# A change to a kernel

A Trainium2 kernel in Tile. Each change is traced through the code before it is run; then its result is given, and at the end why.

## The inputs

From the reference program:

~~~python
kernel_name = 'mk_conv_seq_d2_conv_nchw96_679cf8'
~~~

The reference program's inputs, by name, type and shape:

~~~text
x: float32 [32, 96, 56, 56]
L0_conv_conv_w: float32 [96, 1, 7, 7]
L0_conv_conv_b: float32 [96]
L0_conv_ln_g: float32 [96]
L0_conv_ln_b: float32 [96]
L0_conv_w1: float32 [96, 384]
L0_conv_b1: float32 [384]
L0_conv_w2: float32 [384, 96]
L0_conv_b2: float32 [96]
L0_conv_layer_scale: float32 [96, 1, 1]
L1_conv_conv_w: float32 [96, 1, 5, 5]
L1_conv_conv_b: float32 [96]
L1_conv_x_proj_w: float32 [14, 96]
L1_conv_dt_w: float32 [96, 6]
L1_conv_dt_b: float32 [96]
L1_conv_A_logs: float32 [96, 4]
L1_conv_Ds: float32 [96]
~~~

## The kernel

This version passes the check below.

~~~python
from contextlib import ExitStack
import concourse.bass as bass
import concourse.tile as tile
from concourse import mybir
from concourse._compat import with_exitstack
from concourse.masks import make_identity
F32 = mybir.dt.float32
AF = mybir.ActivationFunctionType
ALU = mybir.AluOpType
PSUM = bass.MemoryType.PSUM
DRAM = bass.MemoryType.DRAM
B, C, H, W = 32, 96, 56, 56
B2, BI = 2, 16
ROWS = B2 * H
COLS = BI * W
HALF = COLS // 2
L = H * W
F = 4 * C
N, R = 4, 6
K1, K2 = 7, 5
WP = 128
W2 = W // 2
MP = 64
P1, P2 = (K1 + 1) // 2, (K2 + 1) // 2
CH = 784
NI = 4
NCH = L // CH
BK = CH // 2
LN_EPS = 1e-5
EPS = 1e-9
RB = 4
CB = 32
DG = C // 3
NG = 3
@with_exitstack
def convnext_then_scan_kernel(
    ctx: ExitStack,
    tc: tile.TileContext,
    x: bass.AP,
    c1w: bass.AP,
    c1b: bass.AP,
    ln_g: bass.AP,
    ln_b: bass.AP,
    w1: bass.AP,
    b1: bass.AP,
    w2: bass.AP,
    b2: bass.AP,
    ls: bass.AP,
    c2w: bass.AP,
    c2b: bass.AP,
    xp: bass.AP,
    xpT: bass.AP,
    dtwT: bass.AP,
    dtb: bass.AP,
    alog: bass.AP,
    ds: bass.AP,
    out: bass.AP,
):
    nc = tc.nc
    const = ctx.enter_context(tc.tile_pool(name="const", bufs=1))
    dram = ctx.enter_context(tc.tile_pool(name="dram", bufs=1, space=DRAM))
    conv1_d = dram.tile([C, ROWS, COLS], F32, name="conv1_d")
    block_d = dram.tile([C, ROWS, COLS], F32, name="block_d")
    conv2_d = dram.tile([C, H, B * W], F32, name="conv2_d")
    du_d = dram.tile([B * NCH, C, 2 * CH], F32, name="du_d")
    rstd_d = dram.tile([ROWS, COLS], F32, name="rstd_d")
    taps1_d = dram.tile([C, 3 * WP * P1], F32, name="taps1_d")
    taps2_d = dram.tile([C, 3 * WP * P2], F32, name="taps2_d")
    def column(src, n, name):
        t = const.tile([n, 1], F32, name=name)
        nc.sync.dma_start(t, src.rearrange("(p o) -> p o", o=1))
        return t
    def across(src, parts, n, name):
        t = const.tile([parts, n], F32, name=name)
        nc.sync.dma_start(t, src.rearrange("(o n) -> o n", o=1).to_broadcast([parts, n]))
        return t
    ident = const.tile([128, 128], F32, name="ident")
    make_identity(nc, ident)
    eps_t = const.tile([128, 1], F32, name="eps_t")
    nc.gpsimd.memset(eps_t, LN_EPS)
    lift_t = const.tile([128, 2], F32, name="lift_t")
    nc.gpsimd.memset(lift_t[:, 0:1], -EPS)
    nc.gpsimd.memset(lift_t[:, 1:2], EPS)
    c1b_t = across(c1b, ROWS, C, "c1b_t")
    c2b_t = across(c2b, 128, C, "c2b_t")
    g_t = column(ln_g, C, "g_t")
    lnb_t = column(ln_b, C, "lnb_t")
    b2_t = column(b2, C, "b2_t")
    ls_t = column(ls, C, "ls_t")
    ls_b = across(ls, 128, C, "ls_b")
    dtb_t = column(dtb, C, "dtb_t")
    ds_t = column(ds, C, "ds_t")
    w1_t = const.tile([C, F], F32, name="w1_t")
    nc.sync.dma_start(w1_t, w1)
    b1_t = const.tile([128, 3], F32, name="b1_t")
    nc.sync.dma_start(b1_t, b1.rearrange("(f p) -> p f", p=128))
    w2_t = const.tile([128, 3, C], F32, name="w2_t")
    nc.sync.dma_start(w2_t, w2.rearrange("(f p) c -> p f c", p=128))
    xp_t = const.tile([R, C], F32, name="xp_t")
    nc.sync.dma_start(xp_t, xp[:R, :])
    xpT_t = const.tile([C, R + 2 * N], F32, name="xpT_t")
    nc.sync.dma_start(xpT_t, xpT)
    dtwT_t = const.tile([R, C], F32, name="dtwT_t")
    nc.sync.dma_start(dtwT_t, dtwT)
    a_t = const.tile([128, NG], F32, name="a_t")
    for g in range(NG):
        nc.sync.dma_start(
            a_t[:, g : g + 1],
            bass.AP(alog.tensor, alog.offset + g * DG, [[1, DG], [C, N], [1, 1]]),
        )
    w1r_t = const.tile([128, C // CB, F], F32, name="w1r_t")
    b1p_t = const.tile([128, 3], F32, name="b1p_t")
    b2r_t = const.tile([128, C // CB], F32, name="b2r_t")
    wd_t = const.tile([C, C], F32, name="wd_t")
    bcw_t = const.tile([C, 32], F32, name="bcw_t")
    pick_t = const.tile([128, 128], F32, name="pick_t")
    sel_t = const.tile([128, DG], F32, name="sel_t")
    dsm_t = const.tile([C, C], F32, name="dsm_t")
    with tc.tile_pool(name="prep", bufs=1) as prep, tc.tile_pool(
        name="prep_ps", bufs=1, space=PSUM
    ) as prep_ps:
        for taps_d, cw, k, flip in ((taps1_d, c1w, K1, False), (taps2_d, c2w, K2, True)):
            kt = prep.tile([C, k, k], F32, name=f"kt{k}")
            nc.sync.dma_start(kt, cw.rearrange("c (i j) -> c i j", j=k))
            pad = prep.tile([C, 3, WP, (k + 1) // 2], F32, name=f"pad{k}")
            nc.vector.memset(pad, 0.0)
            at = H - 1 - k // 2
            for i in range(3):
                for t in range((k + 1) // 2):
                    j = 2 * t + 1 - i
                    if j not in range(k):
                        continue
                    if flip:
                        for r in range(k):
                            nc.vector.tensor_copy(
                                pad[:, i, at + r, t : t + 1], kt[:, k - 1 - r, j : j + 1]
                            )
                    else:
                        nc.vector.tensor_copy(pad[:, i, at : at + k, t], kt[:, :, j])
            nc.sync.dma_start(taps_d, pad.rearrange("c d p t -> c (d p t)"))
        cen = prep.tile([C, C], F32, name="cen")
        nc.vector.tensor_scalar(cen, ident[:C, :C], -1.0 / C, None, ALU.add)
        w1g = prep.tile([C, F], F32, name="w1g")
        nc.vector.tensor_scalar(w1g, w1_t, g_t, None, ALU.mult)
        ps = prep_ps.tile([C, 512], F32, name="ps_w1")
        nc.tensor.matmul(ps[:, :F], lhsT=cen, rhs=w1g, start=True, stop=True)
        for i in range(RB):
            for d in range(C // CB):
                nc.vector.tensor_copy(
                    w1r_t[CB * i : CB * i + CB, d, :], ps[CB * d : CB * d + CB, :F]
                )
        ps = prep_ps.tile([128, 512], F32, name="ps_b1")
        for f in range(3):
            nc.tensor.matmul(
                ps[:, f : f + 1], lhsT=w1_t[:, f * 128 : (f + 1) * 128], rhs=lnb_t,
                start=True, stop=True,
            )
        nc.vector.tensor_add(b1p_t, ps[:, :3], b1_t)
        for f in range(3):
            nc.vector.tensor_mul(w2_t[:, f, :], w2_t[:, f, :], ls_b)
        b2p_t = prep.tile([C, 1], F32, name="b2p_t")
        nc.vector.tensor_mul(b2p_t, b2_t, ls_t)
        for i in range(RB):
            for d in range(C // CB):
                nc.vector.tensor_copy(
                    b2r_t[CB * i : CB * i + CB, d : d + 1], b2p_t[CB * d : CB * d + CB]
                )
        ps = prep_ps.tile([C, 512], F32, name="ps_wd")
        nc.tensor.matmul(ps[:, :C], lhsT=xp_t, rhs=dtwT_t, start=True, stop=True)
        nc.vector.tensor_copy(wd_t, ps[:, :C])
        nc.vector.memset(bcw_t, 0.0)
        nc.vector.tensor_copy(bcw_t[:, : 2 * N], xpT_t[:, R:])
        nc.vector.memset(pick_t, 0.0)
        for k in range(4):
            rows = slice(32 * k, 32 * k + 2 * N)
            at = 32 * k + (k // 2) * N
            nc.vector.tensor_copy(
                pick_t[rows].rearrange("p (d n) -> p d n", n=N),
                ident[rows, at : at + N].rearrange("p (o n) -> p o n", o=1).to_broadcast(
                    [2 * N, DG, N]
                ),
            )
        nc.vector.tensor_reduce(
            sel_t, ident.rearrange("p (d n) -> p d n", n=N), mybir.AxisListType.X, ALU.add
        )
        nc.vector.tensor_scalar(dsm_t, ident[:C, :C], ds_t, None, ALU.mult)
        nc.scalar.activation(a_t, a_t, AF.Exp)
        nc.vector.tensor_scalar(a_t, a_t, -1.0, None, ALU.mult)
    def toeplitz(taps_d, wt, k, c, m):
        n = (k + 1) // 2
        for s in range(2):
            taps = bass.AP(
                taps_d.tensor, taps_d.offset + (c * 3 + 1 - s) * WP * n,
                [[n, H], [WP * n, 2], [1, m * n]],
            )
            nc.sync.dma_start(wt[MP * s : MP * s + H], taps)
        return wt.rearrange("p o m -> p (o m)").rearrange("p (q t) -> p t q", t=n)
    KR = MP + H
    PQ = HALF
    def two(t):
        return t.rearrange("p (s q) -> p s q", s=2)
    with tc.tile_pool(name="c1", bufs=3) as pool, tc.tile_pool(
        name="c1k", bufs=1
    ) as keep, tc.tile_pool(name="c1_ps", bufs=4, space=PSUM) as psum:
        wts = [keep.tile([128, 2, H * P1], F32, name=f"wt1_{i}") for i in range(3)]
        xqs = [keep.tile([128, B2, BI, W2 + 3], F32, name=f"xq_{i}") for i in range(3)]
        for t in wts + xqs:
            nc.vector.memset(t, 0.0)
        first = keep.tile([ROWS, COLS], F32, name="first")
        acc1 = keep.tile([ROWS, COLS], F32, name="acc1")
        acc2 = keep.tile([ROWS, COLS], F32, name="acc2")
        nc.vector.memset(acc1, 0.0)
        nc.vector.memset(acc2, 0.0)
        def by_row(d, s):
            return d[:, s * PQ : (s + 1) * PQ].rearrange("(j m) q -> m j q", j=B2)
        for c in range(C):
            wv = toeplitz(taps1_d, wts[c % 3], K1, c, H)
            xt = pool.tile([128, COLS], F32, name=f"xt1_{c}", tag="xt")
            for j in range(B2):
                nc.sync.dma_start(xt[MP * j : MP * j + H], x[c, j * H : (j + 1) * H])
            xq = xqs[c % 3]
            for j in range(B2):
                xv = xt[MP * j : MP * j + H].rearrange("p (i r s) -> p s i r", i=BI, s=2)
                if j:
                    nc.vector.tensor_copy(xq[:H, j, :, 2 : W2 + 2], xv[:, 1])
                    nc.scalar.copy(xq[MP:KR, j, :, 1 : W2 + 1], xv[:, 0])
                else:
                    nc.gpsimd.tensor_copy(xq[:H, j, :, 2 : W2 + 2], xv[:, 1])
                    nc.scalar.copy(xq[MP:KR, j, :, 1 : W2 + 1], xv[:, 0])
            ps = psum.tile([ROWS, B2, 512], F32, name=f"ps1_{c}", tag="ps")
            for t in range(P1):
                for j in range(B2):
                    nc.tensor.matmul(
                        ps[:, j, :PQ].rearrange("p (i r) -> p i r", i=BI),
                        lhsT=wv[:KR, t],
                        rhs=xq[:KR, j, :, t : t + W2],
                        start=(t == 0),
                        stop=(t == P1 - 1),
                    )
            ht = first if c == 0 else pool.tile([ROWS, COLS], F32, name=f"ht_{c}", tag="ht")
            nc.scalar.activation(
                two(ht), ps[:, :, :PQ], AF.Identity, bias=c1b_t[:, c : c + 1], scale=1.0
            )
            for s in range(2):
                nc.gpsimd.dma_start(by_row(conv1_d[c], s), two(ht)[s * H : (s + 1) * H])
            if c:
                dt = pool.tile([ROWS, COLS], F32, name=f"dt_{c}", tag="dt")
                nc.vector.tensor_sub(dt, ht, first)
                nc.vector.tensor_add(acc1, acc1, dt)
                nc.scalar.activation(dt, dt, AF.Square)
                nc.vector.tensor_add(acc2, acc2, dt)
        sq = keep.tile([ROWS, COLS], F32, name="sq")
        nc.vector.tensor_mul(sq, acc1, acc1)
        nc.vector.scalar_tensor_tensor(
            acc2, in0=sq, scalar=-1.0 / C, in1=acc2, op0=ALU.mult, op1=ALU.add
        )
        nc.vector.tensor_scalar(acc2, acc2, 1.0 / C, 0.0, ALU.mult, ALU.max)
        nc.scalar.activation(acc2, acc2, AF.Sqrt, bias=eps_t[:ROWS], scale=1.0)
        nc.vector.reciprocal(acc1, acc2)
        for s in range(2):
            nc.sync.dma_start(by_row(rstd_d, s), two(acc1)[s * H : (s + 1) * H])
    with tc.tile_pool(name="mlp", bufs=2) as pool, tc.tile_pool(
        name="mlp_h", bufs=3, space=PSUM
    ) as ps_h, tc.tile_pool(name="mlp_o", bufs=2, space=PSUM) as ps_o:
        pin = tc.keep_in_program_order
        blocks = C // CB
        rts: dict = {}
        hts: dict = {}
        xts: dict = {}
        gts: dict = {}
        ots: dict = {}
        def rows_of(d, row, b):
            return d[CB * b : CB * b + CB, row : row + RB, :].rearrange("c r q -> r c q")
        def load_rows(n):
            row = n * RB
            j, m = divmod(row, H)
            rt = pool.tile([128, COLS], F32, name=f"r_{n}", tag="r", bufs=3)
            rts[n] = rt
            nc.sync.dma_start(
                rt, bass.AP(rstd_d.tensor, rstd_d.offset + row * COLS, [[COLS, RB], [0, CB], [1, COLS]])
            )
            for d in range(blocks):
                ht = pool.tile([128, COLS], F32, name=f"h_{n}_{d}", tag="h", bufs=9)
                nc.sync.dma_start(ht, rows_of(conv1_d, row, d))
                hts[n, d] = ht
                xt = pool.tile([128, COLS], F32, name=f"x_{n}_{d}", tag="x", bufs=9)
                for i in range(RB):
                    nc.sync.dma_start(
                        xt[CB * i : CB * i + CB],
                        x[CB * d : CB * d + CB, j * H + H - 1 - m - i, :],
                    )
                xts[n, d] = xt
        def normalise(n, d):
            pin(nc.vector.tensor_mul(hts[n, d], hts[n, d], rts[n]))
        def hidden(n, s, f):
            phs = [
                ps_h.tile([128, 2, 512], F32, name=f"ph_{n}_{s}_{f}_{a}", tag="ph")
                for a in range(RB // 2)
            ]
            for d in range(blocks):
                for i in range(RB):
                    rows = slice(CB * i, CB * i + CB)
                    pin(nc.tensor.matmul(
                        phs[i // 2][:, i % 2, :HALF],
                        lhsT=w1r_t[rows, d, f * 128 : (f + 1) * 128],
                        rhs=hts[n, d][rows, s * HALF : (s + 1) * HALF],
                        start=(d == 0),
                        stop=(d == blocks - 1),
                        tile_position=(CB * i, 0),
                    ))
            for a, ph in enumerate(phs):
                gt = pool.tile([128, 2, HALF], F32, name=f"g_{n}_{s}_{f}_{a}", tag="g", bufs=15)
                nc.scalar.activation(
                    gt, ph[:, :, :HALF], AF.Gelu, bias=b1p_t[:, f : f + 1], scale=1.0
                )
                gts[n, s, f, a] = gt
        def result(n, s, d):
            po = ps_o.tile([128, 512], F32, name=f"po_{n}_{s}_{d}", tag="po")
            for f in range(3):
                for i in range(RB):
                    pin(nc.tensor.matmul(
                        po[CB * i : CB * i + CB, :HALF],
                        lhsT=w2_t[:, f, CB * d : CB * d + CB],
                        rhs=gts[n, s, f, i // 2][:, i % 2],
                        start=(f == 0),
                        stop=(f == 2),
                        tile_position=(0, CB * i),
                    ))
            if s == 0:
                ots[n, d] = pool.tile([128, COLS], F32, name=f"o_{n}_{d}", tag="o", bufs=5)
            ot = ots[n, d]
            pairs = "p (i r) -> p i r"
            pin(nc.vector.scalar_tensor_tensor(
                two(ot)[:, s].rearrange(pairs, i=BI),
                in0=po[:, :HALF].rearrange(pairs, i=BI),
                scalar=b2r_t[:, d : d + 1],
                in1=xts[n, d].rearrange("p (i r s) -> p s i r", i=BI, s=2)[:, s],
                op0=ALU.add,
                op1=ALU.add,
            ))
            if s == 1:
                nc.gpsimd.dma_start(rows_of(block_d, n * RB, d), ot)
        groups = ROWS // RB
        parts = groups * 2
        load_rows(0)
        load_rows(1)
        for d in range(blocks):
            normalise(0, d)
        for k in range(parts + 1):
            n = k // 2
            if k % 2 == 0 and n + 2 < groups:
                load_rows(n + 2)
            for f in range(3):
                if k < parts:
                    hidden(n, k % 2, f)
                if k:
                    result((k - 1) // 2, (k - 1) % 2, f)
                if k % 2 and n + 1 < groups:
                    normalise(n + 1, f)
    with tc.tile_pool(name="c2", bufs=3) as pool, tc.tile_pool(
        name="c2k", bufs=1
    ) as keep, tc.tile_pool(name="c2_ps", bufs=4, space=PSUM) as psum:
        wts = [keep.tile([128, 2, MP * P2], F32, name=f"wt2_{i}") for i in range(3)]
        xps = [keep.tile([128, B2, PQ], F32, name=f"xp2_{i}") for i in range(3)]
        for t in wts + xps:
            nc.vector.memset(t, 0.0)
        for c in range(C):
            wv = toeplitz(taps2_d, wts[c % 3], K2, c, MP)
            xt = xps[c % 3]
            for s in range(2):
                nc.sync.dma_start(xt[MP * s : MP * s + H], by_row(block_d[c], s))
            ps = psum.tile([128, B2, 512], F32, name=f"ps2_{c}", tag="ps")
            for i, t in enumerate((1, 0, 2)):
                lo, hi = max(0, 1 - t), W2 - max(0, t - 1)
                for j in range(B2):
                    nc.tensor.matmul(
                        ps[:, j, :PQ].rearrange("p (i r) -> p i r", i=BI)[:, :, lo:hi],
                        lhsT=wv[:KR, t],
                        rhs=xt[:KR, j].rearrange("p (i r) -> p i r", i=BI)[
                            :, :, lo + t - 1 : hi + t - 1
                        ],
                        start=(i == 0),
                        stop=(i == 2),
                    )
            st = pool.tile([H, B2, BI, W2, 2], F32, name=f"st_{c}", tag="st")
            for s in range(2):
                rows = slice(MP * s, MP * s + H)
                nc.scalar.activation(
                    st.rearrange("p j i r s -> p s j i r")[:, s],
                    ps[rows, :, :PQ].rearrange("p j (i r) -> p j i r", i=BI),
                    AF.Silu, bias=c2b_t[rows, c : c + 1], scale=1.0,
                )
            nc.gpsimd.dma_start(conv2_d[c], st.rearrange("p j i r s -> p (j i r s)"))
    with tc.tile_pool(name="sc", bufs=2) as pool, tc.tile_pool(
        name="sc_k", bufs=1, space=PSUM
    ) as ps_k, tc.tile_pool(name="sc_ps", bufs=2, space=PSUM) as ps_bc, tc.tile_pool(
        name="sc_y", bufs=1, space=PSUM
    ) as ps_y:
        pin = tc.keep_in_program_order
        pv = ps_k.tile([128, 1024], F32, name="pv")
        nc.vector.memset(pv, 0.0)
        zero = pv[:, 1023:1024].to_broadcast([128, CH])
        run = pv[:, :CH]
        steps = B * NCH
        units = steps * NG
        xts: dict = {}
        dus: dict = {}
        bns: dict = {}
        bts: dict = {}
        cts: dict = {}
        reps: dict = {}
        ready: dict = {}
        done: dict = {}
        pys: dict = {}
        pzs: dict = {}
        pks: dict = {}
        carry_p = pool.tile([128, NI * NG], F32, name="carry_p", bufs=1)
        carry_h = pool.tile([128, NI * NG], F32, name="carry_h", bufs=1)
        def place(k):
            p, i = divmod(k, NI)
            return p // NCH * NI + i, p % NCH
        def load(p):
            b, q = place(p * NI)
            hq = H // NCH
            xt = pool.tile([C, hq, NI * W], F32, name=f"xs_{p}", tag="xs", bufs=3)
            pin(nc.sync.dma_start(
                xt,
                conv2_d[:, q * hq : (q + 1) * hq, b * W : (b + NI) * W],
            ))
            xts[p] = xt
        def tokens(k, s):
            p, i = divmod(k, NI)
            hh = H // NCH // 2
            rows = slice(s * hh, (s + 1) * hh) if s is not None else slice(None)
            return xts[p][:, rows, i * W : (i + 1) * W]
        def half(ps, s):
            return ps[:, s, :BK].rearrange("p (h w) -> p h w", w=W)
        def product(ps, wt, k, start=True, stop=True):
            for s in range(2):
                pin(nc.tensor.matmul(
                    half(ps, s), lhsT=wt, rhs=tokens(k, s), start=start, stop=stop
                ))
        def delta_in(k):
            pzs[k] = ps_bc.tile([128, 2, 512], F32, name=f"pz_{k}", tag="bc")
            product(pzs[k][:C], wd_t, k)
        def delta(k):
            du = pool.tile([C, 2, CH], F32, name=f"du_{k}", tag="du", bufs=5)
            o, z = two(du[:, 0, :]), pzs.pop(k)[:C, :, :BK]
            pin(nc.scalar.activation(o, z, AF.Softplus, bias=dtb_t, scale=1.0))
            dus[k] = du
        def rows_bc(k):
            pn = ps_bc.tile([128, 2, 512], F32, name=f"pn_{k}", tag="bc")
            for i in range(4):
                pin(nc.tensor.matmul(
                    half(pn[32 * i : 32 * i + 32], 0), lhsT=bcw_t, rhs=tokens(k, i % 2),
                    start=True, stop=True, tile_position=(0, 32 * i),
                ))
            bn = pool.tile([128, BK], F32, name=f"bn_{k}", tag="bn", bufs=5)
            pin(nc.scalar.copy(bn, pn[:, 0, :BK]))
            bns[k] = bn
        def delta_x(k):
            d, u = (dus[k][:, i, :].rearrange("p (h w) -> p h w", w=W) for i in range(2))
            pin(nc.gpsimd.tensor_mul(u, d, tokens(k, None)))
            pin(nc.sync.dma_start(du_d[k], dus.pop(k).rearrange("p i t -> p (i t)")))
        def spread_bc_in(k):
            bn = bns.pop(k)
            pk = [ps_bc.tile([128, 2, 512], F32, name=f"pk_{k}_{i}", tag="bc") for i in range(2)]
            for i in range(4):
                rows = slice(32 * i, 32 * i + 2 * N)
                pin(nc.tensor.matmul(
                    pk[i // 2][:, i % 2, :BK], lhsT=pick_t[rows], rhs=bn[rows],
                    start=True, stop=True, tile_position=(32 * i, 0),
                ))
            pks[k] = pk
        def spread_bc(k):
            pk = pks.pop(k)
            bt = pool.tile([128, CH], F32, name=f"bt_{k}", tag="bt", bufs=2)
            ct = pool.tile([128, CH], F32, name=f"ct_{k}", tag="ct", bufs=3)
            pin(nc.scalar.copy(two(bt), pk[0][:, :, :BK]))
            pin(nc.scalar.copy(two(ct), pk[1][:, :, :BK]))
            bts[k], cts[k] = bt, ct
        def spread_du(i):
            k, g = divmod(i, NG)
            rep = pool.tile([128, 2, CH], F32, name=f"rep_{i}", tag="rep", bufs=4)
            du = du_d[k, g * DG : (g + 1) * DG, :]
            src = bass.AP(du.tensor, du.offset, [du.ap[0], [0, N], *du.ap[1:]])
            pin(nc.sync.dma_start(rep.rearrange("p i t -> p (i t)"), src))
            reps[i] = rep
        def decay(i):
            da = pool.tile([128, CH], F32, name=f"da_{i}", tag="da", bufs=5)
            g = i % NG
            pin(nc.scalar.activation(da, reps[i][:, 0, :], AF.Exp, scale=a_t[:, g : g + 1]))
            ready[i] = da
        def clamp(i):
            da = ready[i]
            pin(nc.scalar.activation(da, da, AF.Relu, bias=lift_t[:, 0:1], scale=1.0))
            pin(nc.scalar.activation(da, da, AF.Identity, bias=lift_t[:, 1:2], scale=1.0))
        def drive(i):
            ut = pool.tile([128, CH], F32, name=f"u_{i}", tag="u", bufs=5)
            pin(nc.gpsimd.tensor_mul(ut, reps.pop(i)[:, 1, :], bts[i // NG]))
            ready[i] = ready[i], ut
        def scan(i):
            k, g = divmod(i, NG)
            (b, q), col = place(k), k % NI * NG + g
            da, ut = ready.pop(i)
            pin(nc.vector.tensor_tensor_scan(
                run, da, zero, carry_p[:, col : col + 1] if q else 1.0 / EPS, ALU.mult, ALU.add
            ))
            if q < NCH - 1:
                pin(nc.vector.tensor_copy(carry_p[:, col : col + 1], run[:, CH - 1 : CH]))
            pin(nc.vector.scalar_tensor_tensor(
                run, in0=run, scalar=1.0, in1=ut, op0=ALU.min, op1=ALU.mult
            ))
            ht = pool.tile([128, CH], F32, name=f"hs_{i}", tag="hs", bufs=3)
            pin(nc.vector.tensor_tensor_scan(
                ht, da, run, carry_h[:, col : col + 1] if q else 0.0, ALU.mult, ALU.add
            ))
            done[i] = ht
        def weigh(i):
            k, g = divmod(i, NG)
            q, col = place(k)[1], k % NI * NG + g
            hc = pool.tile([128, CH], F32, name=f"hc_{i}", tag="hc", bufs=3)
            ht = done.pop(i)
            pin(nc.gpsimd.tensor_mul(hc, ht, cts[k]))
            if q < NCH - 1:
                pin(nc.gpsimd.tensor_copy(carry_h[:, col : col + 1], ht[:, CH - 1 : CH]))
            done[i] = hc
        def gather(i):
            k, g = divmod(i, NG)
            if g == 0:
                pys[k] = ps_y.tile([C, 2, 512], F32, name=f"py_{k}", tag="py")
                product(pys[k], dsm_t, k, stop=False)
            hc = done.pop(i)
            for s in range(2):
                pin(nc.tensor.matmul(
                    pys[k][g * DG : (g + 1) * DG, s, :BK], lhsT=sel_t,
                    rhs=hc[:, s * BK : (s + 1) * BK], start=False, stop=True,
                    tile_position=(0, g * DG),
                ))
        def store(k):
            b, q = place(k)
            yt = pool.tile([C, CH], F32, name=f"y_{k}", tag="y")
            pin(nc.scalar.copy(two(yt), pys.pop(k)[:, :, :BK]))
            pin(nc.sync.dma_start(out[b, :, q * CH : (q + 1) * CH], yt))
        def at_step(i, fn):
            if i % NG == 0 and 0 <= i // NG < steps:
                fn(i // NG)
        def at_unit(i, fn):
            if 0 <= i < units:
                fn(i)
        PER = NI * NG
        PC = steps // NI
        for i in range(-10, units + 3):
            p, at = divmod(i + 10, PER)
            first = p * NI
            if at == 9 and p + 2 < PC:
                load(p + 2)
            at_unit(i + 6, spread_du)
            if i >= 2:
                at_step(i - 4, store)
            at_unit(i - 1, weigh)
            if p < PC and at == 0:
                if p == 0:
                    load(0)
                    load(1)
            at_step(i + 4, spread_bc)
            if p < PC and at == 0:
                delta_in(first)
                delta_in(first + 1)
            at_unit(i + 3, decay)
            if p < PC and at == 1:
                delta(first)
                delta(first + 1)
                delta_in(first + 2)
                delta_in(first + 3)
            at_unit(i + 3, clamp)
            if p < PC and at == 1:
                delta(first + 2)
                delta(first + 3)
            if p < PC and 1 <= at <= NI:
                delta_x(first + at - 1)
            if p < PC and 2 <= at <= 3:
                rows_bc(first + 2 * at - 4)
                rows_bc(first + 2 * at - 3)
            at_step(i + 5, spread_bc_in)
            at_unit(i + 3, drive)
            at_unit(i, scan)
            at_unit(i - 1, gather)
def kernel(**inputs):
    import numpy as np
    import concourse.bacc as bacc
    from concourse.bass_utils import run_bass_kernel_spmd
    v = {k: np.asarray(a) for k, a in inputs.items()}
    laid = {
        "x": v["x"].reshape(B2, BI, C, H, W).transpose(2, 0, 3, 1, 4).reshape(C, ROWS, COLS),
        "c1w": v["L0_conv_conv_w"].reshape(C, K1 * K1),
        "c1b": v["L0_conv_conv_b"],
        "ln_g": v["L0_conv_ln_g"],
        "ln_b": v["L0_conv_ln_b"],
        "w1": v["L0_conv_w1"],
        "b1": v["L0_conv_b1"],
        "w2": v["L0_conv_w2"],
        "b2": v["L0_conv_b2"],
        "ls": v["L0_conv_layer_scale"].reshape(C),
        "c2w": v["L1_conv_conv_w"].reshape(C, K2 * K2),
        "c2b": v["L1_conv_conv_b"],
        "xp": v["L1_conv_x_proj_w"],
        "xpT": v["L1_conv_x_proj_w"].T,
        "dtwT": v["L1_conv_dt_w"].T,
        "dtb": v["L1_conv_dt_b"],
        "alog": v["L1_conv_A_logs"].T.reshape(N * C),
        "ds": v["L1_conv_Ds"],
    }
    nc = bacc.Bacc("TRN2", target_bir_lowering=False, num_devices=1)
    arrays, args = {}, []
    for name, a in laid.items():
        a = np.ascontiguousarray(a)
        arrays[f"in_{name}_dram"] = a
        args.append(
            nc.dram_tensor(
                f"in_{name}_dram", a.shape, mybir.dt.from_np(a.dtype), kind="ExternalInput"
            ).ap()
        )
    args.append(nc.dram_tensor("out_0_dram", (B, C, L), F32, kind="ExternalOutput").ap())
    with tile.TileContext(nc) as tc:
        convnext_then_scan_kernel(tc, *args)
    r = run_bass_kernel_spmd(nc, [arrays], core_ids=[0])
    return r.results[0]["out_0_dram"].reshape(B, C, H, W)
~~~

## The check

Each version is built for the chip and then run in the instruction-level simulator with its race detector on. The run must end, and the outputs must be finite and agree with the reference within bounds. A version can fail by a data race, a semaphore race, a deadlock, NaN or inf, wrong values, a read of memory that it has not written, or a refusal by the build. The simulator fills memory that was never written with NaN and refuses most reads of bytes that still belong to an earlier tile. Tile gives a tile its slot at its first write; tiles of one tag take their slots in the order in which the code first writes them, while other ready work may be reordered; a deadlock over slots is found when the kernel is built.

## Change 1, to the kernel above

~~~diff
--- before.py
+++ after.py
@@ -22,10 +22,11 @@
 W2 = W // 2
 MP = 64
 P1, P2 = (K1 + 1) // 2, (K2 + 1) // 2
-CH = 784
-NI = 4
+CH = 1568
+NI = 2
 NCH = L // CH
-BK = CH // 2
+HT = CH // 2
+BK = HT // 2
 LN_EPS = 1e-5
 EPS = 1e-9
 RB = 4
@@ -62,7 +63,7 @@
     conv1_d = dram.tile([C, ROWS, COLS], F32, name="conv1_d")
     block_d = dram.tile([C, ROWS, COLS], F32, name="block_d")
     conv2_d = dram.tile([C, H, B * W], F32, name="conv2_d")
-    du_d = dram.tile([B * NCH, C, 2 * CH], F32, name="du_d")
+    du_d = dram.tile([B * NCH, C, 2, CH], F32, name="du_d")
     rstd_d = dram.tile([ROWS, COLS], F32, name="rstd_d")
     taps1_d = dram.tile([C, 3 * WP * P1], F32, name="taps1_d")
     taps2_d = dram.tile([C, 3 * WP * P2], F32, name="taps2_d")
@@ -393,13 +394,11 @@
             nc.gpsimd.dma_start(conv2_d[c], st.rearrange("p j i r s -> p (j i r s)"))
     with tc.tile_pool(name="sc", bufs=2) as pool, tc.tile_pool(
         name="sc_k", bufs=1, space=PSUM
-    ) as ps_k, tc.tile_pool(name="sc_ps", bufs=2, space=PSUM) as ps_bc, tc.tile_pool(
-        name="sc_y", bufs=1, space=PSUM
-    ) as ps_y:
+    ) as ps_k, tc.tile_pool(name="sc_ps", bufs=2, space=PSUM) as psum:
         pin = tc.keep_in_program_order
-        pv = ps_k.tile([128, 1024], F32, name="pv")
+        pv = ps_k.tile([128, 2048], F32, name="pv")
         nc.vector.memset(pv, 0.0)
-        zero = pv[:, 1023:1024].to_broadcast([128, CH])
+        zero = pv[:, 2047:2048].to_broadcast([128, CH])
         run = pv[:, :CH]
         steps = B * NCH
         units = steps * NG
@@ -409,100 +408,90 @@
         bts: dict = {}
         cts: dict = {}
         reps: dict = {}
-        ready: dict = {}
-        done: dict = {}
-        pys: dict = {}
+        hss: dict = {}
         pzs: dict = {}
-        pks: dict = {}
         carry_p = pool.tile([128, NI * NG], F32, name="carry_p", bufs=1)
         carry_h = pool.tile([128, NI * NG], F32, name="carry_h", bufs=1)
+        HQ = H // NCH
         def place(k):
             p, i = divmod(k, NI)
             return p // NCH * NI + i, p % NCH
+        def bank_pair(name):
+            return psum.tile([128, 2, 512], F32, name=name, tag="bc")
         def load(p):
             b, q = place(p * NI)
-            hq = H // NCH
-            xt = pool.tile([C, hq, NI * W], F32, name=f"xs_{p}", tag="xs", bufs=3)
+            xt = pool.tile([C, HQ, NI * W], F32, name=f"xs_{p}", tag="xs", bufs=3)
             pin(nc.sync.dma_start(
-                xt,
-                conv2_d[:, q * hq : (q + 1) * hq, b * W : (b + NI) * W],
+                xt, conv2_d[:, q * HQ : (q + 1) * HQ, b * W : (b + NI) * W]
             ))
             xts[p] = xt
-        def tokens(k, s):
+        def tokens(k, s, n):
             p, i = divmod(k, NI)
-            hh = H // NCH // 2
-            rows = slice(s * hh, (s + 1) * hh) if s is not None else slice(None)
-            return xts[p][:, rows, i * W : (i + 1) * W]
+            hh = HQ // n
+            return xts[p][:, s * hh : (s + 1) * hh, i * W : (i + 1) * W]
         def half(ps, s):
             return ps[:, s, :BK].rearrange("p (h w) -> p h w", w=W)
-        def product(ps, wt, k, start=True, stop=True):
+        def delta_in(k, h):
+            pzs[k, h] = bank_pair(f"pz_{k}_{h}")
             for s in range(2):
                 pin(nc.tensor.matmul(
-                    half(ps, s), lhsT=wt, rhs=tokens(k, s), start=start, stop=stop
+                    half(pzs[k, h][:C], s), lhsT=wd_t, rhs=tokens(k, 2 * h + s, 4),
+                    start=True, stop=True,
                 ))
-        def delta_in(k):
-            pzs[k] = ps_bc.tile([128, 2, 512], F32, name=f"pz_{k}", tag="bc")
-            product(pzs[k][:C], wd_t, k)
-        def delta(k):
-            du = pool.tile([C, 2, CH], F32, name=f"du_{k}", tag="du", bufs=5)
-            o, z = two(du[:, 0, :]), pzs.pop(k)[:C, :, :BK]
+        def delta(k, h):
+            du = pool.tile([C, 2, HT], F32, name=f"du_{k}_{h}", tag="du", bufs=4)
+            o, z = two(du[:, 0, :]), pzs.pop((k, h))[:C, :, :BK]
             pin(nc.scalar.activation(o, z, AF.Softplus, bias=dtb_t, scale=1.0))
-            dus[k] = du
+            dus[k, h] = du
+        def delta_x(k, h):
+            du = dus.pop((k, h))
+            d, u = (du[:, i, :].rearrange("p (h w) -> p h w", w=W) for i in range(2))
+            pin(nc.gpsimd.tensor_mul(u, d, tokens(k, h, 2)))
+            pin(nc.sync.dma_start(du_d[k][:, :, h * HT : (h + 1) * HT], du))
         def rows_bc(k):
-            pn = ps_bc.tile([128, 2, 512], F32, name=f"pn_{k}", tag="bc")
-            for i in range(4):
+            pn = bank_pair(f"pn_{k}")
+            for h in range(2):
+                for i in range(4):
+                    pin(nc.tensor.matmul(
+                        half(pn[32 * i : 32 * i + 32], h), lhsT=bcw_t,
+                        rhs=tokens(k, 2 * h + i % 2, 4),
+                        start=True, stop=True, tile_position=(0, 32 * i),
+                    ))
+            bn = pool.tile([128, 2, BK], F32, name=f"bn_{k}", tag="bn")
+            pin(nc.scalar.copy(bn, pn[:, :, :BK]))
+            bns[k] = bn
+        def spread(k, kind, h):
+            to, name = ((bts, "bt"), (cts, "ct"))[kind]
+            if h == 0:
+                to[k] = pool.tile([128, CH], F32, name=f"{name}_{k}", tag=name)
+            pk = bank_pair(f"pk_{k}_{kind}_{h}")
+            for s in range(2):
+                at = 32 * (2 * kind + s)
+                rows = slice(at, at + 2 * N)
                 pin(nc.tensor.matmul(
-                    half(pn[32 * i : 32 * i + 32], 0), lhsT=bcw_t, rhs=tokens(k, i % 2),
-                    start=True, stop=True, tile_position=(0, 32 * i),
+                    pk[:, s, :BK], lhsT=pick_t[rows], rhs=bns[k][rows, h],
+                    start=True, stop=True, tile_position=(at, 0),
                 ))
-            bn = pool.tile([128, BK], F32, name=f"bn_{k}", tag="bn", bufs=5)
-            pin(nc.scalar.copy(bn, pn[:, 0, :BK]))
-            bns[k] = bn
-        def delta_x(k):
-            d, u = (dus[k][:, i, :].rearrange("p (h w) -> p h w", w=W) for i in range(2))
-            pin(nc.gpsimd.tensor_mul(u, d, tokens(k, None)))
-            pin(nc.sync.dma_start(du_d[k], dus.pop(k).rearrange("p i t -> p (i t)")))
-        def spread_bc_in(k):
-            bn = bns.pop(k)
-            pk = [ps_bc.tile([128, 2, 512], F32, name=f"pk_{k}_{i}", tag="bc") for i in range(2)]
-            for i in range(4):
-                rows = slice(32 * i, 32 * i + 2 * N)
-                pin(nc.tensor.matmul(
-                    pk[i // 2][:, i % 2, :BK], lhsT=pick_t[rows], rhs=bn[rows],
-                    start=True, stop=True, tile_position=(32 * i, 0),
-                ))
-            pks[k] = pk
-        def spread_bc(k):
-            pk = pks.pop(k)
-            bt = pool.tile([128, CH], F32, name=f"bt_{k}", tag="bt", bufs=2)
-            ct = pool.tile([128, CH], F32, name=f"ct_{k}", tag="ct", bufs=3)
-            pin(nc.scalar.copy(two(bt), pk[0][:, :, :BK]))
-            pin(nc.scalar.copy(two(ct), pk[1][:, :, :BK]))
-            bts[k], cts[k] = bt, ct
+            pin(nc.scalar.copy(two(to[k][:, h * HT : (h + 1) * HT]), pk[:, :, :BK]))
         def spread_du(i):
             k, g = divmod(i, NG)
             rep = pool.tile([128, 2, CH], F32, name=f"rep_{i}", tag="rep", bufs=4)
-            du = du_d[k, g * DG : (g + 1) * DG, :]
-            src = bass.AP(du.tensor, du.offset, [du.ap[0], [0, N], *du.ap[1:]])
+            du = du_d[k, g * DG : (g + 1) * DG, :, :]
+            src = bass.AP(du.tensor, du.offset, [du.ap[0], [0, N], [1, 2 * CH]])
             pin(nc.sync.dma_start(rep.rearrange("p i t -> p (i t)"), src))
             reps[i] = rep
         def decay(i):
-            da = pool.tile([128, CH], F32, name=f"da_{i}", tag="da", bufs=5)
-            g = i % NG
-            pin(nc.scalar.activation(da, reps[i][:, 0, :], AF.Exp, scale=a_t[:, g : g + 1]))
-            ready[i] = da
-        def clamp(i):
-            da = ready[i]
+            g, da = i % NG, reps[i][:, 0, :]
+            pin(nc.scalar.activation(da, da, AF.Exp, scale=a_t[:, g : g + 1]))
             pin(nc.scalar.activation(da, da, AF.Relu, bias=lift_t[:, 0:1], scale=1.0))
             pin(nc.scalar.activation(da, da, AF.Identity, bias=lift_t[:, 1:2], scale=1.0))
         def drive(i):
-            ut = pool.tile([128, CH], F32, name=f"u_{i}", tag="u", bufs=5)
-            pin(nc.gpsimd.tensor_mul(ut, reps.pop(i)[:, 1, :], bts[i // NG]))
-            ready[i] = ready[i], ut
+            ut = reps[i][:, 1, :]
+            pin(nc.gpsimd.tensor_mul(ut, ut, bts[i // NG]))
         def scan(i):
             k, g = divmod(i, NG)
-            (b, q), col = place(k), k % NI * NG + g
-            da, ut = ready.pop(i)
+            q, col = place(k)[1], k % NI * NG + g
+            da, ut = (reps[i][:, j, :] for j in range(2))
             pin(nc.vector.tensor_tensor_scan(
                 run, da, zero, carry_p[:, col : col + 1] if q else 1.0 / EPS, ALU.mult, ALU.add
             ))
@@ -511,81 +500,71 @@
             pin(nc.vector.scalar_tensor_tensor(
                 run, in0=run, scalar=1.0, in1=ut, op0=ALU.min, op1=ALU.mult
             ))
-            ht = pool.tile([128, CH], F32, name=f"hs_{i}", tag="hs", bufs=3)
+            ht = pool.tile([128, CH], F32, name=f"hs_{i}", tag="hs", bufs=5)
             pin(nc.vector.tensor_tensor_scan(
                 ht, da, run, carry_h[:, col : col + 1] if q else 0.0, ALU.mult, ALU.add
             ))
-            done[i] = ht
+            hss[i] = ht
         def weigh(i):
             k, g = divmod(i, NG)
             q, col = place(k)[1], k % NI * NG + g
-            hc = pool.tile([128, CH], F32, name=f"hc_{i}", tag="hc", bufs=3)
-            ht = done.pop(i)
-            pin(nc.gpsimd.tensor_mul(hc, ht, cts[k]))
+            ht = hss[i]
             if q < NCH - 1:
                 pin(nc.gpsimd.tensor_copy(carry_h[:, col : col + 1], ht[:, CH - 1 : CH]))
-            done[i] = hc
-        def gather(i):
-            k, g = divmod(i, NG)
-            if g == 0:
-                pys[k] = ps_y.tile([C, 2, 512], F32, name=f"py_{k}", tag="py")
-                product(pys[k], dsm_t, k, stop=False)
-            hc = done.pop(i)
+            pin(nc.gpsimd.tensor_mul(ht, ht, cts[k]))
+        def gather(k, h):
+            py = bank_pair(f"py_{k}_{h}")
             for s in range(2):
                 pin(nc.tensor.matmul(
-                    pys[k][g * DG : (g + 1) * DG, s, :BK], lhsT=sel_t,
-                    rhs=hc[:, s * BK : (s + 1) * BK], start=False, stop=True,
-                    tile_position=(0, g * DG),
+                    half(py[:C], s), lhsT=dsm_t, rhs=tokens(k, 2 * h + s, 4),
+                    start=True, stop=False,
                 ))
-        def store(k):
+            for s in range(2):
+                cols = slice((2 * h + s) * BK, (2 * h + s + 1) * BK)
+                for g in range(NG):
+                    pin(nc.tensor.matmul(
+                        py[g * DG : (g + 1) * DG, s, :BK], lhsT=sel_t,
+                        rhs=hss[k * NG + g][:, cols], start=False, stop=True,
+                        tile_position=(0, g * DG),
+                    ))
             b, q = place(k)
-            yt = pool.tile([C, CH], F32, name=f"y_{k}", tag="y")
-            pin(nc.scalar.copy(two(yt), pys.pop(k)[:, :, :BK]))
-            pin(nc.sync.dma_start(out[b, :, q * CH : (q + 1) * CH], yt))
-        def at_step(i, fn):
-            if i % NG == 0 and 0 <= i // NG < steps:
-                fn(i // NG)
+            yt = pool.tile([C, HT], F32, name=f"y_{k}_{h}", tag="y")
+            pin(nc.scalar.copy(two(yt), py[:C, :, :BK]))
+            pin(nc.sync.dma_start(out[b, :, q * CH + h * HT : q * CH + (h + 1) * HT], yt))
         def at_unit(i, fn):
             if 0 <= i < units:
                 fn(i)
         PER = NI * NG
         PC = steps // NI
-        for i in range(-10, units + 3):
-            p, at = divmod(i + 10, PER)
-            first = p * NI
-            if at == 9 and p + 2 < PC:
-                load(p + 2)
-            at_unit(i + 6, spread_du)
-            if i >= 2:
-                at_step(i - 4, store)
+        halves = [(i, h) for i in range(NI) for h in range(2)]
+        for i in range(-12, units + 2):
+            p, at = divmod(i + 8, PER)
+            g = i % NG
+            if at == 3 and p + 1 < PC:
+                load(p + 1)
+            at_unit(i + 3, spread_du)
             at_unit(i - 1, weigh)
-            if p < PC and at == 0:
-                if p == 0:
-                    load(0)
-                    load(1)
-            at_step(i + 4, spread_bc)
-            if p < PC and at == 0:
-                delta_in(first)
-                delta_in(first + 1)
-            at_unit(i + 3, decay)
-            if p < PC and at == 1:
-                delta(first)
-                delta(first + 1)
-                delta_in(first + 2)
-                delta_in(first + 3)
-            at_unit(i + 3, clamp)
-            if p < PC and at == 1:
-                delta(first + 2)
-                delta(first + 3)
-            if p < PC and 1 <= at <= NI:
-                delta_x(first + at - 1)
-            if p < PC and 2 <= at <= 3:
-                rows_bc(first + 2 * at - 4)
-                rows_bc(first + 2 * at - 3)
-            at_step(i + 5, spread_bc_in)
-            at_unit(i + 3, drive)
+            at_unit(i + 2, decay)
+            at_unit(i + 1, drive)
+            if g == 1 and 0 <= (i + 2) // NG < steps:
+                for h in range(2):
+                    spread((i + 2) // NG, 0, h)
+            if g == 2 and 0 <= (i + 1) // NG < steps:
+                for h in range(2):
+                    spread((i + 1) // NG, 1, h)
+            if g == 2 and 0 <= (i + 4) // NG < steps:
+                rows_bc((i + 4) // NG)
+            if 0 <= p < PC and at == 0:
+                for j, h in halves:
+                    delta_in(p * NI + j, h)
+                    delta(p * NI + j, h)
+            if 0 <= p < PC and at < 4:
+                j, h = halves[at]
+                delta_x(p * NI + j, h)
             at_unit(i, scan)
-            at_unit(i - 1, gather)
+            if g == 0 and 0 <= i // NG - 1 < steps:
+                for h in range(2):
+                    gather(i // NG - 1, h)
 def kernel(**inputs):
     import numpy as np
     import concourse.bacc as bacc
~~~

### Trace

1. The hunks in diff order.
   - Constants: `CH` 1568, `NI` 2, `HT` 784, `BK` 392, `NCH` 2.
   - `du_d` becomes `[64, C, 2, CH]`.
   - PSUM: `pv` is `[128, 2048]`, `zero` is column 2047, pool `ps_y` goes, and one tag "bc" (bufs=2) serves all pairs.
   - `load` changes its row count and `tokens(k, s, n)` its arguments.
   - `delta_in`, `delta` and `delta_x` work on halves (tag "du", bufs=4).
   - `rows_bc` fills `bn` `[128, 2, BK]` (bufs=2), and `spread` fills bt/ct by kind and half (bufs=2).
   - `decay` and `drive` work in place in `rep` (bufs=4), with no "da" or "u" tags.
   - `scan` writes hs (bufs=5) and `weigh` works in place on it.
   - `gather(k, h)` also stores.
   - The schedule loop is new.

2. PSUM space. `pv` is 2048 × 4 = 8192 bytes, 4 banks. "bc" is 2 slots of 2 banks. That makes 8 of 8, which fits exactly. `run` covers columns 0..1567 and `zero` is column 2047, so the scan output never overwrites the zero. Only VectorE touches those four banks, and PE and ACT use the other four, so no bank is shared between `pv` and a matmul. Each matmul writes 392 fp32 into one 512-column bank.

3. SBUF space, bytes per partition: xs 28·112·4 = 12544 × 3 = 37632; du 6272 × 4 = 25088; bn 3136 × 2 = 6272; bt and ct 12544 each; rep 12544 × 4 = 50176; hs 6272 × 5 = 31360; y 3136 × 2 = 6272. The sum is 181888. The const pool adds about 12 KB (w1r 4608, w1 1536, w2 1152, the rest small). The total is near 194000. The Trainium skill gives about 208 KiB usable, 212992, so some 19 KB remain.

4. Shapes. `HQ` = 28. `tokens(k, s, 4)` gives 7 × 56 = 392 and `tokens(k, h, 2)` gives 14 × 56 = 784. `half` yields 7 × 56, matching. In `delta`, `two(du[:, 0, :])` is `[96, 2, 392]` against `[:C, :, :BK]`, equal. `du_d[k][:, :, h * HT : (h + 1) * HT]` is `[96, 2, 784]`, the shape of `du`. The hand-built source in `spread_du` has 32 rows at stride `du.ap[0]`, 4 repeats and 3136 contiguous elements; memory order is d for all CH, then u, which is what `rep` `[128, 2, CH]` expects.

5. Do quarters land where they belong? `rows_bc` puts quarter `2 * h + i % 2` into partition group i, half h. `spread` reads group `2 * kind + s` at half h, whose quarter is 2h+s, and writes pk bank s. The copy goes to `to[k][:, h * HT : (h + 1) * HT]` viewed by `two`, so quarter 2h+s ends at columns (2h+s)·392. `pick_t` selects B for groups 0, 1 and C for 2, 3, as kind does. The mapping is right. The two row tiles of one `spread` write different banks s, so the row-tile collision does not arise.

6. Start of the schedule. i=-12: p=-1, at=2, nothing. i=-11: at=3, `load(0)`. i=-8: p=0, at=0, four `delta_in`/`delta` pairs, then `delta_x(0,0)`. i=-7, -6, -5: the other three `delta_x`, with `load(1)` at -5. i=-4: g=2, `rows_bc(0)`. i=-3: `spread_du(0)`, after both halves of `du_d[0]`. i=-2: `decay(0)`, and g=1 gives `spread(0, 0, h)`. i=-1: `drive(0)` reads `bts[0]`, present; `spread(0, 1, h)` and `rows_bc(1)`. i=0: `scan(0)`. i=1: `weigh(0)` reads `cts[0]`, present. i=3: `weigh(2)`, then `gather(0)`. Each name exists before its read.

7. Middle trip, i=3m+1 and 3m+2. `drive(3m+2)` uses bt_m before `spread(m+1, 0)`; `drive(3m+3)` uses bt_{m+1} in the next trip. `spread_du` for step 2p starts at i=6p-3, and its last `delta_x` ran at 6p-7; step 2p+1 starts at 6p, with its last at 6p-5. Reads of `du_d` follow its writes, and both are accesses of the tracked tile.

8. Slots.
   - rep_{i+3} replaces rep_{i-1}, whose last reader is `scan(i-1)`, one trip earlier.
   - hs: `scan(3k+5)` replaces hs_{3k}, last read by `gather(k)` at 3k+3. `scan(3k+3)` runs before that gather but replaces hs_{3k-2}, gathered at trip 3k. Five slots suffice.
   - bt_{m+1} at 3m+1 replaces bt_{m-1}, last used at 3m-2. ct_{m+1} at 3m+2 replaces ct_{m-1}, last used by `weigh(3m-1)` at 3m.
   - bn_{m+2} at 3m+2 replaces bn_m, last used at 3m-1.
   - xs: `load(p+3)` at 6p+7; the last reader of xs_p is `gather(2p+1)` at 6p+6.
   - du: four are written at at=0, and the previous four were finished by at=3.
   - "bc": every pair is written and copied out by ACT before the next is asked for.

   No pinned instruction waits for one later in the program, so no slot cycle forms.

9. In-place work. `decay` rewrites `reps[i][:, 0, :]` on ACT, and `drive` rewrites half 1 on Pool: disjoint bytes. `scan` reads both later, through edges that Tile draws on the same tile. In `weigh` the carry copy of `ht[:, CH - 1 : CH]` comes before `tensor_mul(ht, ht, cts[k])`, so the carry is the unweighted state. Each Pool core owns the same partitions in both instructions, and Tile orders the pair. Could `scan` still need the old hs? It takes its state from `carry_h` only.

10. Carries. `place` gives p = k//2, b = p//2·2 + k%2, q = p%2. Column `k % NI * NG + g` returns after 6 units. Unit i writes carry_p in `scan(i)` and carry_h in `weigh(i)` at trip i+1; unit i+6 reads at trip i+6. The six columns fit the six-wide tiles. For q=0 the constants are used, so unwritten carries are not read. The longer scan multiplies the same values in the same sequence.

11. Operand rules. The first scan has da in SBUF and zero in PSUM; the middle op has run in PSUM and ut in SBUF; the last has da in SBUF and run in PSUM. One PSUM tensor input each. Pool touches only SBUF. All DMA sides are SBUF or DRAM.

12. Accumulation in `gather`. The `dsm_t` matmul with start=True clears bank s over quadrants 0 to 2 and writes 96 partitions; the three `sel_t` matmuls with start=False then add into quadrant g on the same columns. The second start is in the other bank, so it clears no bit that is still needed. hs for all three g is weighed by then. The ACT copy reads `py[:C, :, :BK]`, all written.

13. End. The range stops at i=193. `scan(191)` is at 191, `weigh(191)` at 192, `gather(63)` at 192 (192//3-1 = 63). Both halves are stored; b up to 31 and q up to 1 cover the whole output. The last load is p=30 giving `load(31)`. Nothing is dropped.

14. No fault was found. The riskiest new access is the in-place hs buffer, read late by `gather` while later scans take slots; `bufs=5` with `gather` at trip 3k+3 and reuse at `scan(3k+5)` closes it. The exact 8-bank fit is the next risk and it adds up. The forecast is that the version will pass.

Verdict before the run: it passes the check (chance of passing: 88 in 100).

### Result

The version passed the check.

## Why change 1 passed

A near version deadlocked:

~~~text
DeadlockException: Deadlock detected!
Tile xs_3_10838 (needed by I-10839, InstDMACopy from kernel.py::424) is waiting for a slot of tag 'xs' of pool 'sc' (bufs=3); all of that tag's slots are held by xs_0_10620, xs_1_10622, xs_2_10665.
Tile pn_3_10901 (needed by I-10902, InstMatmult from kernel.py::455) is waiting for a slot of tag 'bc' of pool 'sc_ps' (bufs=2); all of that tag's slots are held by pk_2_1_0_10893, pk_2_1_1_10897.
If the tiles on a line above must be live at the same time, raise bufs= for their tag or give some of them another tag.
  line 607, in kernel: with tile.TileContext(nc) as tc:
~~~

From that version to this one:

~~~diff
--- before.py
+++ after.py
@@ -538,12 +538,9 @@
         PC = steps // NI
         halves = [(i, h) for i in range(NI) for h in range(2)]
-        for i in range(-11, units + 2):
+        for i in range(-12, units + 2):
             p, at = divmod(i + 8, PER)
             g = i % NG
-            if at == 0:
-                if p == 0:
-                    load(0)
-                if p + 1 < PC:
-                    load(p + 1)
+            if at == 3 and p + 1 < PC:
+                load(p + 1)
             at_unit(i + 3, spread_du)
             at_unit(i - 1, weigh)
~~~

The deciding place is tag `xs` with its three slots; its margin of one trip is no wider than that of `rep`. `load(p+3)` needs the slot of `xs_p`, and the last reader of `xs_p` is `gather(2p+1)` at trip 6p+6, through `tokens`. `if at == 3 and p + 1 < PC:` issues that load at trip 6p+7, one trip later. With pinned order, the load never waits for something behind it.

The near version loaded at `at == 0`, so `load(3)` came at trip 4, while `gather(1)` came at trip 6. From the printed order, the likely cycle is:
- the load blocks `spread_du(7)`, the next pinned DMA of trip 4;
- `decay(7)` at trip 5 waits for that `rep`;
- the scalar copies of the two `spread(2, 1, h)` pairs sit behind it, so `pk_2_1_0` and `pk_2_1_1` keep both "bc" slots;
- `pn_3` at trip 5 gets none, and `gather(1)` behind it never frees `xs_0`.

The message names both waits: `xs_3` with `xs_0`, `xs_1`, `xs_2` holding, and `pn_3` with those two pairs. The rule that slots are taken in code order is the check's; the trips come from the code. The other moved line, `range(-12, …)`, adds only trip -12, where nothing is issued; `load(0)` falls at -11.

On a chip. No chip run of this version is shown, and a pass in the simulator leaves that open.

The trace in hindsight. The forecast was right. Step 8 decided it: "`load(p+3)` at 6p+7; the last reader of xs_p is `gather(2p+1)` at 6p+6" recounts correctly, and that one-trip margin is exactly what the near version lacked. The space sum 181888, the `hs`, `bt`, `ct`, `bn` and `rep` reuse trips and the end of the range also recount. Step 14 ranked the `hs` buffer as the riskiest reuse; the near run shows that `xs` was at least as tight, though step 8 had already closed it. The result settles the doubts on slots, space and values for the simulator. Step 10's remark that the longer scan multiplies the same values in the same sequence follows from the code; no printed line says how the scan rounds its state.

To carry over. When a pinned Tile schedule is regrouped, compute for each rotating tag the trip of the load that reuses a slot and the trip of the old tile's last reader, late consumers such as `gather` included. A pinned load must come after that reader wherever the reader depends, directly or through a chain, on pinned work queued behind the load, or the two close a cycle.
